# A change to a kernel

A Trainium2 kernel in Tile for eight cores. Each change is traced through the code before it is run; then its result is given, and at the end why.

## The inputs

From the reference program:

~~~python
kernel_name = 'mk_adj_ffn_d1_adj_r2_12a894'
_drawn_inputs = setup_float32
def setup_float32(seed: int=0):
    np.random.seed(seed)
    _w = jnp.asarray
    def _rec_inputs():
        import jax
        import jax.numpy as jnp
        _gk = jax.random.key(0)
        x = -0.0005207 + 1.001 * jax.random.normal(jax.random.fold_in(_gk, 1), (4096, 128), jnp.float32)
        _a = jax.random.bernoulli(jax.random.fold_in(_gk, 2), 0.00195312, (4096, 4096))
        _af = _a.astype(jnp.float32)
        adj = _af
        return (x, adj)
    x, adj = _rec_inputs()
    def _L0_gnn_setup():
        import jax, jax.numpy as jnp
        import numpy as np
        N, M, D = (4096, 4096, 128)
        GAMMA = 0.1
        NEG = -9000000000000000.0
        XAVIER_GAIN = 1.414
        key = jax.random.key(0)
        k1, k2, k3, k4, k5 = jax.random.split(key, 5)
        input1 = jax.random.normal(k1, (N, D), dtype=jnp.float32)
        input2 = jax.random.normal(k2, (M, D), dtype=jnp.float32)
        adj = (jax.random.uniform(k3, (N, M)) < 0.004).astype(jnp.float32)
        std = XAVIER_GAIN * float(np.sqrt(2.0 / (D + 1)))
        a1 = jax.random.normal(k4, (D, 1), dtype=jnp.float32) * std
        a2 = jax.random.normal(k5, (D, 1), dtype=jnp.float32) * std
        return {'input1': input1, 'input2': input2, 'adj': adj, 'a1': a1, 'a2': a2}
    _L0_gnn_all = _L0_gnn_setup()
    _L0_gnn_in = {k: v for k, v in _L0_gnn_all.items() if k in ('input2', 'a1', 'a2')}
    del _L0_gnn_all
    def _L0_ffn_setup():
        import jax, jax.numpy as jnp
        import numpy as np
        IN_CH = 128
        OUT_CH = 128
        key = jax.random.key(0)
        kx, kw, kb = jax.random.split(key, 3)
        x = jax.random.normal(kx, (8, 2048, IN_CH), dtype=jnp.float32)
        bound = 1.0 / np.sqrt(IN_CH)
        weight = jax.random.uniform(kw, (OUT_CH, IN_CH), dtype=jnp.float32, minval=-bound, maxval=bound)
        bias = jax.random.uniform(kb, (OUT_CH,), dtype=jnp.float32, minval=-bound, maxval=bound)
        return {'x': x, 'weight': weight, 'bias': bias}
    _L0_ffn_all = _L0_ffn_setup()
    _L0_ffn_in = {k: v for k, v in _L0_ffn_all.items() if k in ('weight', 'bias')}
    del _L0_ffn_all
    return {'x': x, 'adj': adj, 'L0_gnn_input2': _L0_gnn_in['input2'], 'L0_gnn_a1': _L0_gnn_in['a1'], 'L0_gnn_a2': _L0_gnn_in['a2'], 'L0_ffn_weight': _L0_ffn_in['weight'], 'L0_ffn_bias': _L0_ffn_in['bias']}
def setup_float32(seed=0):
    import zlib
    import numpy as np
    out = dict(_drawn_inputs(seed))
    spreads = {}
    factors = {'L0_ffn_bias': 3.466}
    for name, (base, spread) in spreads.items():
        noise = np.random.default_rng([zlib.crc32(name.encode()), seed]).standard_normal(out[name].shape)
        drawn = base * np.exp(spread * noise) if base else spread * noise
        out[name] = jnp.asarray(drawn.astype(out[name].dtype))
    for name, factor in factors.items():
        out[name] = (out[name] * factor).astype(out[name].dtype)
    return out
def setup_inputs():
    return {k: jnp.asarray(v).astype(jnp.bfloat16) for k, v in setup_float32(0).items()}
~~~

## The kernel

This version passes the check below.

~~~python
import math
import concourse.bass as bass
import concourse.tile as tile
from concourse import mybir
from concourse.masks import make_identity
BF = mybir.dt.bfloat16
F32 = mybir.dt.float32
I32 = mybir.dt.int32
ALU = mybir.AluOpType
ACT = mybir.ActivationFunctionType
AX = mybir.AxisListType
ET = mybir.EngineType
PSUM = bass.MemoryType.PSUM
N_IT = 4
N_JT = 32
LOG_SCALE = 72.0 * math.log(2.0)
LN_EPS = 1e-5
T_LIMIT = 20.0
RHO_LIMIT = 2.0 ** 25
NEG_BIG = -3.0e38
DEN_TINY = 2.0 ** -110
SETS = (range(0, 7), range(7, 10), range(10, 12), range(12, 14), range(14, 16), range(16, 19), range(19, 23), range(23, 32))
D1, P1, A1, A3, D2, P2, A2, D3 = SETS
X_HI, X_LO = 1.109375, 1.0 / 0.9 - 1.109375
CUT = 16
def input_shard_spec():
    return {
        "x": (("core_a", "core_b", "hbm"), None),
        "adj": (("core_a", "core_b", "hbm"), None),
    }
def kernel(tc, ins, outs):
    nc = tc.nc
    x, adj, vin = ins["x"], ins["adj"], ins["L0_gnn_input2"]
    a1, a2, wf, bias = ins["L0_gnn_a1"], ins["L0_gnn_a2"], ins["L0_ffn_weight"], ins["L0_ffn_bias"]
    out = outs[0]
    with (
        tc.tile_pool(name="const", bufs=1) as cp,
        tc.tile_pool(name="big", bufs=1) as bp,
        tc.tile_pool(name="work", bufs=2) as wp,
        tc.tile_pool(name="dram", bufs=1, space=bass.MemoryType.DRAM) as dp,
        tc.tile_pool(name="tp", bufs=2, space=PSUM) as tpp,
        tc.tile_pool(name="acc", bufs=1, space=PSUM) as accp,
        tc.tile_pool(name="misc", bufs=1, space=PSUM) as mp,
        tc.manual_schedule(engines={ET.PE, ET.DVE, ET.Activation, ET.SP, ET.Pool}),
    ):
        nc.scalar.preload_act_table_set("natural_log_exp_and_others")
        xs = cp.tile([128, N_IT, 128], BF, name="xs")
        nc.sync.dma_start(out=xs[:], in_=x[:, :].rearrange("(t p) d -> p t d", p=128))
        a1s = cp.tile([128, 1], BF, name="a1s")
        a2s = cp.tile([128, 1], BF, name="a2s")
        nc.scalar.dma_start(out=a1s[:], in_=a1[:, :])
        nc.scalar.dma_start(out=a2s[:], in_=a2[:, :])
        ws = cp.tile([128, 128], BF, name="ws")
        nc.scalar.dma_start(out=ws[:], in_=wf[:, :])
        bs = cp.tile([1, 128], BF, name="bs")
        nc.scalar.dma_start(out=bs[:], in_=bias[:].rearrange("(a d) -> a d", a=1))
        vT = [bp.tile([128, 1, 2048], BF, name=f"vT{h}") for h in range(2)]
        for h in range(2):
            nc.sync.dma_start_transpose(out=vT[h][:], in_=vin[h * 2048:(h + 1) * 2048, :])
        PIECES = {it: ((0, CUT), (CUT, N_JT)) for it in range(N_IT)}
        aTt = {}
        for h in range(2):
            for it in range(N_IT):
                lo, hi = PIECES[it][h]
                aTt[it, lo] = bp.tile([128, hi - lo, 128], BF, name=f"aT{it}_{lo}")
                nc.sync.dma_start_transpose(out=aTt[it, lo][:], in_=adj[it * 128:(it + 1) * 128, lo * 128:hi * 128])
        def aT(it, lo, hi):
            for a, b in PIECES[it]:
                if a <= lo and hi <= b:
                    return aTt[it, a][:, lo - a:hi - a, :]
        warm = cp.tile([128, 128], BF, name="warm")
        nc.vector.memset(warm[:], -1.0)
        ones = cp.tile([128, 512], BF, name="ones")
        nc.vector.memset(ones[:], 1.0)
        nls = cp.tile([128, 1], F32, name="nls")
        nc.vector.memset(nls[:], -LOG_SCALE)
        epsc = cp.tile([128, 1], F32, name="epsc")
        nc.vector.memset(epsc[:], LN_EPS)
        epsz = cp.tile([128, 1], F32, name="epsz")
        nc.vector.memset(epsz[:], LN_EPS / 0.81)
        rb = cp.tile([128, 1], F32, name="rb")
        nc.vector.memset(rb[:], 40.0 * math.log(2.0) - math.log(9.0))
        tinyd = cp.tile([128, 1], F32, name="tinyd")
        nc.vector.memset(tinyd[:], DEN_TINY * 2.0 ** 40)
        ident = cp.tile([128, 128], BF, name="ident")
        make_identity(nc, ident[:])
        identf = cp.tile([128, 128], F32, name="identf")
        make_identity(nc, identf[:])
        idx = cp.tile([128, 2, 128], BF, name="idx")
        nc.vector.tensor_scalar(out=idx[:, 0, :], in0=ident[:], scalar1=X_HI, scalar2=None, op0=ALU.mult)
        nc.vector.tensor_scalar(out=idx[:, 1, :], in0=ident[:], scalar1=X_LO, scalar2=None, op0=ALU.mult)
        va = []
        for g in range(4):
            vg = bp.tile([128, 8, 130], BF, name=f"va{g}")
            nc.gpsimd.memset(vg[:, :, 128:130], 1.0)
            va.append(vg)
        wm = accp.tile([128, 512], F32, name="wm", tag="acc2")
        def spin(n):
            for _ in range(n):
                nc.tensor.matmul(wm[:, 0:128], lhsT=warm[:], rhs=warm[:], start=True, stop=True)
        spin(21)
        ea = cp.tile([128, N_JT], F32, name="ea")
        eb = cp.tile([128, N_JT], F32, name="eb")
        t_all = cp.tile([128, N_JT], F32, name="t_all")
        t2 = cp.tile([128, N_JT], F32, name="t2")
        tps = mp.tile([128, 512], F32, name="tps", tag="m")
        tvs, accs = {}, {}
        def v_cols(jt):
            return vT[jt // 16][:, 0, (jt % 16) * 128:(jt % 16) * 128 + 128]
        def v_dot(g):
            for jt in range(g * 8, g * 8 + 8):
                nc.tensor.matmul(tps[:, jt:jt + 1], lhsT=v_cols(jt), rhs=a2s[:],
                                 start=(jt == 0), stop=(jt % 8 == 7), skip_group_check=True)
        def v_back(g, bs=range(8)):
            if g not in tvs:
                tvs[g] = tpp.tile([128, 1024], BF, name="tv", tag="tp")
            for b in bs:
                nc.tensor.transpose(tvs[g][:, b * 128:(b + 1) * 128], v_cols(g * 8 + b), ident[:])
        def v_aug(g, eng=None):
            src = tvs[g][:].rearrange("p (b d) -> p b d", b=8)
            if eng is None:
                nc.scalar.activation(va[g][:, :, 0:128], src, ACT.Copy)
            else:
                eng.tensor_copy(out=va[g][:, :, 0:128], in_=src)
        def v_exp(lo, hi):
            hs = slice(lo, hi)
            nc.scalar.activation(ea[:, hs], tps[:, hs], ACT.Exp, bias=nls[:])
            nc.scalar.activation(eb[:, hs], tps[:, hs], ACT.Exp, bias=nls[:], scale=0.2)
        aggs, atts = {}, {}
        def product(it, jts, lhs, dst, first, last):
            for jt in jts:
                nc.tensor.matmul(dst, lhsT=lhs(jt), rhs=va[jt // 8][:, jt % 8, 0:129],
                                 start=(first and jt == 0), stop=(last and jt == N_JT - 1), skip_group_check=True)
        LO, HI = range(0, CUT), range(CUT, N_JT)
        def resid(it):
            t = accp.tile([128, 512], F32, name=f"acc{it}", tag=f"acc{it}")
            aggs[it] = t[:, 0:129]
            if it < N_IT - 1:
                atts[it] = t[:, 256:385]
            else:
                atts[it] = mp.tile([128, 512], F32, name="att", tag="m")[:, 0:129]
            for h in range(2):
                nc.tensor.matmul(aggs[it][:, 0:128], lhsT=idx[:, h, :], rhs=xs[:, it, :], start=(h == 0), stop=False,
                                 skip_group_check=True)
        def agg(it, jts):
            product(it, jts, lambda jt: aT(it, jt, jt + 1)[:, 0, :], aggs[it], False, True)
        st = cp.tile([128, N_IT, 6], F32, name="st")
        mv = cp.tile([128, N_IT, 2], F32, name="mv")
        rs = cp.tile([128, N_IT], F32, name="rs")
        sc = cp.tile([128, 2, N_IT], F32, name="sc")
        sb = cp.tile([128, 2, N_IT], BF, name="sb")
        xT = cp.tile([128, 512], BF, name="xT")
        rho = cp.tile([128, 512], BF, name="rho")
        chk = cp.tile([128, 2], F32, name="chk")
        xmb = cp.tile([128, N_IT, 128], F32, name="xmb")
        us = [bp.tile([128, len(r), 512], BF, name=f"u{r[0]}") for r in SETS]
        def u(jt):
            for r, t in zip(SETS, us):
                if jt in r:
                    return t[:, jt - r[0], :]
        def upper(eng, jts):
            for jt in jts:
                eng.tensor_scalar(out=u(jt), in0=rho[:], scalar1=ea[:, jt:jt + 1], scalar2=eb[:, jt:jt + 1],
                                  op0=ALU.mult, op1=ALU.max)
        def upper_act(jts):
            lrs = [wp.tile([128, 512], F32, name="lr", bufs=4) for _ in jts]
            for jt, lr in zip(jts, lrs):
                nc.scalar.activation(lr[:], sp[:], ACT.Relu, bias=t_all[:, jt:jt + 1])
            for jt, lr in zip(jts, lrs):
                nc.scalar.activation(u(jt), lr[:], ACT.Exp, scale=0.8, bias=t2[:, jt:jt + 1])
        misc = accp.tile([128, 512], F32, name="misc", tag="acc3")
        bb = cp.tile([128, 128], F32, name="bb")
        wT = cp.tile([128, 128], BF, name="wT")
        tx = tpp.tile([128, 1024], BF, name="tx", tag="tp")
        for t in range(N_IT):
            nc.tensor.transpose(tx[:, t * 128:(t + 1) * 128], xs[:, t, :], ident[:])
        nc.tensor.matmul(misc[:, 260:261], lhsT=warm[:], rhs=a1s[:], start=True, stop=True)
        for t in range(N_IT):
            nc.vector.bn_stats(out=st[:, t, :], in_=xs[:, t, :])
        for t in range(N_IT):
            nc.vector.bn_aggr(out=mv[:, t, :], in_=st[:, t, :])
        nc.scalar.activation(xT[:], tx[:, 0:512], ACT.Copy)
        nc.scalar.activation(rs[:], mv[:, :, 1], ACT.Ln, bias=epsc[:])
        nc.scalar.activation(rs[:], rs[:], ACT.Exp, scale=-0.5)
        spin(7)
        for t in range(N_IT):
            nc.tensor.matmul(misc[:, 256 + t:257 + t], lhsT=xT[:, t * 128:(t + 1) * 128], rhs=a1s[:], start=True, stop=True)
        spin(6)
        wst = cp.tile([128, 1], F32, name="wst")
        wc = cp.tile([128, 128], BF, name="wc")
        nc.scalar.activation(wc[:], ws[:], ACT.Copy, scale=1.0 / 128.0, accum_out=wst[:])
        nc.gpsimd.tensor_scalar(out=wc[:], in0=ws[:], scalar1=wst[:], scalar2=None, op0=ALU.subtract)
        nc.vector.scalar_tensor_tensor(out=sc[:, 0, :], in0=mv[:, :, 0], scalar=misc[:, 260:261], in1=misc[:, 256:260],
                                       op0=ALU.mult, op1=ALU.add)
        nc.vector.tensor_tensor(out=sc[:, 1, :], in0=sc[:, 0, :], in1=rs[:], op=ALU.mult)
        nc.vector.tensor_tensor(out=sb[:, 0, :], in0=sc[:, 0, :], in1=rs[:], op=ALU.mult)
        nc.vector.tensor_tensor(out=sb[:, 1, :], in0=sc[:, 1, :], in1=sb[:, 0, :], op=ALU.subtract)
        v_dot(0)
        v_back(0)
        v_exp(0, 8)
        sp = mp.tile([128, 512], F32, name="sp", tag="sp")
        for h in range(2):
            for t in range(N_IT):
                nc.tensor.matmul(sp[:, t * 128:(t + 1) * 128], lhsT=sb[:, h, t:t + 1].broadcast_to([128, 128]),
                                 rhs=ident[:], start=(h == 0 and t == 0), stop=(h == 1), skip_group_check=True)
        v_dot(1)
        nc.tensor.matmul(misc[:, 128:256], lhsT=ones[0:1, 0:128], rhs=bs[:], start=True, stop=True)
        v_aug(0, nc.vector)
        v_back(1)
        nc.scalar.activation(rho[:], sp[:], ACT.Exp, scale=0.8, accum_out=chk[:, 0:1])
        nc.scalar.activation(bb[:], misc[:, 128:256], ACT.Copy)
        v_aug(1)
        v_dot(2)
        v_dot(3)
        okc = cp.tile([128, 1], BF, name="okc")
        okr = cp.tile([128, 1], F32, name="okr")
        flag = cp.tile([1, 1], I32, name="flag")
        upper(nc.vector, range(0, 1))
        nc.vector.tensor_scalar(out=okr[:], in0=chk[:, 0:1], scalar1=RHO_LIMIT, scalar2=None, op0=ALU.is_le)
        upper(nc.vector, range(1, 2))
        nc.vector.tensor_reduce(out=chk[:, 1:2], in_=tps[:, 0:N_JT], axis=AX.X, op=ALU.max, apply_absolute_value=True)
        upper(nc.vector, range(2, 3))
        nc.vector.scalar_tensor_tensor(out=okc[:], in0=chk[:, 1:2], scalar=T_LIMIT, in1=okr[:],
                                       op0=ALU.is_le, op1=ALU.mult)
        v_exp(8, 32)
        nc.scalar.activation(t_all[:], tps[:, 0:N_JT], ACT.Copy)
        for it in range(3):
            resid(it)
        v_back(2)
        nc.tensor.matmul(misc[0:1, 0:1], lhsT=okc[:], rhs=ones[:, 0:1], start=True, stop=True)
        v_back(3)
        upper(nc.gpsimd, P1)
        upper(nc.gpsimd, P2)
        upper(nc.vector, range(3, 4))
        nc.vector.tensor_scalar(out=flag[:], in0=misc[0:1, 0:1], scalar1=127.5, scalar2=None, op0=ALU.is_lt)
        nc.vector.tensor_scalar(out=t2[:], in0=t_all[:], scalar1=0.2, scalar2=-LOG_SCALE, op0=ALU.mult, op1=ALU.add)
        upper(nc.vector, D1[4:])
        upper_act(A1)
        upper_act(A3)
        agg(0, LO)
        v_aug(2)
        v_aug(3)
        upper_act(A2[:2])
        upper_act(A2[2:])
        unsafe = nc.values_load(flag[0:1, 0:1], engines=[ET.DVE, ET.SP, ET.Activation], min_val=0, max_val=1)
        with tc.If(unsafe > 0):
            t_dram = dp.tile([4096], F32, name="t_dram")
            m_dram = dp.tile([512], F32, name="m_dram")
            with tc.tile_pool(name="slow", bufs=1) as fp:
                nc.sync.dma_start(out=t_dram[:].rearrange("(c p) -> p c", p=128), in_=t_all[:])
                s_bc = fp.tile([128, 512], F32, name="s_bc")
                nc.scalar.activation(s_bc[:], sp[:], ACT.Copy)
                t_bc = fp.tile([128, 1024], F32, name="t_bc")
                rows = fp.tile([128, 1024], BF, name="rows")
                pen = fp.tile([128, 1024], F32, name="pen")
                mt = fp.tile([128, N_IT, 4], F32, name="mt")
                for g in range(4):
                    gs = slice(g * 1024, (g + 1) * 1024)
                    nc.sync.dma_start(out=t_bc[:], in_=t_dram[gs].rearrange("(a n) -> a n", a=1).broadcast_to([128, 1024]))
                    for it in range(N_IT):
                        nc.sync.dma_start(out=rows[:], in_=adj[it * 128:(it + 1) * 128, gs])
                        nc.vector.tensor_scalar(out=pen[:], in0=rows[:], scalar1=0.0, scalar2=NEG_BIG,
                                                op0=ALU.is_le, op1=ALU.mult)
                        nc.vector.tensor_tensor(out=pen[:], in0=pen[:], in1=t_bc[:], op=ALU.add)
                        nc.vector.tensor_reduce(out=mt[:, it, g:g + 1], in_=pen[:], axis=AX.X, op=ALU.max)
                mt2 = fp.tile([128, N_IT], F32, name="mt2")
                nc.vector.tensor_reduce(out=mt2[:], in_=mt[:], axis=AX.X, op=ALU.max)
                nc.sync.dma_start(out=m_dram[:].rearrange("(t p) -> p t", p=128), in_=mt2[:])
                m = fp.tile([128, 512], F32, name="m")
                nc.sync.dma_start(out=m[:], in_=m_dram[:].rearrange("(a n) -> a n", a=1).broadcast_to([128, 512]))
                nc.vector.tensor_tensor(out=m[:], in0=m[:], in1=s_bc[:], op=ALU.add)
                nc.vector.scalar_tensor_tensor(out=m[:], in0=m[:], scalar=0.2, in1=m[:], op0=ALU.mult, op1=ALU.max)
                for jt in range(N_JT):
                    z = fp.tile([128, 512], F32, name="z")
                    nc.vector.tensor_scalar(out=z[:], in0=s_bc[:], scalar1=t_all[:, jt:jt + 1], scalar2=None, op0=ALU.add)
                    nc.vector.scalar_tensor_tensor(out=z[:], in0=z[:], scalar=0.2, in1=z[:], op0=ALU.mult, op1=ALU.max)
                    nc.vector.tensor_tensor(out=z[:], in0=z[:], in1=m[:], op=ALU.subtract)
                    nc.vector.tensor_scalar(out=z[:], in0=z[:], scalar1=0.0, scalar2=-200.0, op0=ALU.min, op1=ALU.max)
                    nc.scalar.activation(z[:], z[:], ACT.Exp, bias=nls[:])
                    nc.vector.tensor_copy(out=u(jt), in_=z[:])
        mine = bp.tile([128, N_IT, 128], BF, name="mine")
        every = bp.tile([128, N_IT, 1024], BF, name="every")
        w = [bp.tile([128, N_JT, 128], BF, name=f"w{it}") for it in range(N_IT)]
        def wts(it, r):
            lo, hi = r[0], r[-1] + 1
            for rr, t in zip(SETS, us):
                if lo in rr:
                    nc.vector.tensor_tensor(out=w[it][:, lo:hi, :], in0=aT(it, lo, hi),
                                            in1=t[:, lo - rr[0]:hi - rr[0], it * 128:(it + 1) * 128], op=ALU.min)
        def att(it, jts):
            product(it, jts, lambda jt: w[it][:, jt, :], atts[it], it == N_IT - 1, True)
        def step(it, r):
            wts(it, r)
            att(it, r)
        def upper_safe(r):
            with tc.If(unsafe == 0):
                upper(nc.vector, r)
        qs, nds, zs, rss, svs, zTs, zps = {}, {}, {}, {}, {}, {}, {}
        incs = []
        def epi_c(it, fast=False):
            q = qs[it] = wp.tile([128, 1], F32, name="q", bufs=4)
            den = atts[it][:, 128:129]
            if fast:
                nc.vector.tensor_scalar(out=q[:], in0=den, scalar1=DEN_TINY, scalar2=9.0, op0=ALU.max, op1=ALU.mult)
            else:
                nc.scalar.activation(q[:], den, ACT.Ln, bias=tinyd[:], scale=2.0 ** 40)
                nc.scalar.activation(q[:], q[:], ACT.Exp, scale=-1.0, bias=rb[:])
        def epi_i(it):
            nc.vector.reciprocal(out=qs[it][:], in_=qs[it][:])
        def epi_n(it, eng):
            nds[it] = wp.tile([128, 128], F32, name="nd", bufs=4)
            if eng is nc.vector:
                nc.vector.tensor_scalar(out=nds[it][:], in0=atts[it][:, 0:128], scalar1=qs[it][:], scalar2=None,
                                        op0=ALU.mult)
            else:
                nc.scalar.activation(nds[it][:], atts[it][:, 0:128], ACT.Copy, scale=qs[it][:])
        def epi_z(it):
            z = zs[it] = wp.tile([128, 128], F32, name="z", bufs=4)
            nc.vector.scalar_tensor_tensor(out=z[:], in0=nds[it][:], scalar=aggs[it][:, 128:129],
                                           in1=aggs[it][:, 0:128], op0=ALU.mult, op1=ALU.add)
        def epi_xa(it, eng):
            if eng is nc.scalar:
                nc.scalar.activation(xmb[:, it, :], zs[it][:], ACT.Copy, scale=0.9)
            else:
                eng.tensor_scalar(out=xmb[:, it, :], in0=zs[it][:], scalar1=0.9, scalar2=None, op0=ALU.mult)
        def epi_x(it):
            nc.gpsimd.tensor_tensor(out=xmb[:, it, :], in0=bb[:], in1=xmb[:, it, :], op=ALU.add)
        def epi_bn(it):
            svs[it] = wp.tile([128, 8], F32, name="sv", bufs=4)
            nc.vector.bn_stats(out=svs[it][:, 0:6], in_=zs[it][:])
        def epi_ag(it):
            nc.vector.bn_aggr(out=svs[it][:, 6:8], in_=svs[it][:, 0:6])
        def epi_t(it):
            t = tpp.tile([128, 512], F32, name="zT", tag="tp")
            nc.tensor.transpose(t[:, 0:128], zs[it][:], identf[:])
            zps[it] = t
        def epi_e(it, eng):
            zTs[it] = wp.tile([128, 128], BF, name="zTs", bufs=4)
            if eng is nc.vector:
                nc.vector.tensor_copy(out=zTs[it][:], in_=zps[it][:, 0:128])
            else:
                nc.scalar.activation(zTs[it][:], zps[it][:, 0:128], ACT.Copy)
        def epi_r(it):
            r = rss[it] = wp.tile([128, 1], F32, name="rr", bufs=4)
            nc.scalar.activation(r[:], svs[it][:, 7:8], ACT.Ln, bias=epsz[:])
            nc.scalar.activation(r[:], r[:], ACT.Exp, scale=-0.5)
        def epi_f(it):
            nc.tensor.matmul(aggs[it][:, 0:128], lhsT=zTs[it][:], rhs=wT[:], start=True, stop=True)
        upper_safe(D3[2:])
        wts(0, D1[:3])
        agg(1, LO[8:])
        resid(3)
        agg(1, LO[:8])
        wts(1, A1)
        wts(1, D1)
        wts(2, D1)
        wts(1, A3)
        upper_safe(D2)
        wts(0, A1)
        att(0, D1[:3])
        wts(0, A3)
        att(1, A1)
        wts(3, D2)
        wts(1, P1)
        wts(3, D1)
        agg(2, LO[8:])
        agg(2, LO[:8])
        att(1, D1)
        att(1, A3)
        wts(0, D1[3:])
        att(2, D1)
        agg(3, LO[8:])
        agg(3, LO[:8])
        att(1, P1)
        wts(2, D2)
        tw = tpp.tile([128, 1024], BF, name="tw", tag="tp")
        nc.tensor.transpose(tw[:, 0:128], wc[:], ident[:])
        nc.scalar.activation(wT[:], tw[:, 0:128], ACT.Copy)
        att(3, D1)
        wts(2, A3)
        wts(0, D2)
        att(0, A3)
        att(0, D1[3:])
        wts(3, A3)
        wts(2, A1)
        att(2, A3)
        agg(0, HI[:8])
        wts(0, P1)
        upper_safe(D3[:2])
        att(2, A1)
        att(2, D2)
        wts(0, D3)
        att(0, D2)
        att(0, A1)
        wts(1, P2)
        att(0, P1)
        with tc.collective(replica_groups=[list(range(8))], shared_outs=[every[:]], sems=N_IT) as cc:
            def epi_o(it):
                nc.vector.scalar_tensor_tensor(out=mine[:, it, :], in0=aggs[it][:, 0:128], scalar=rss[it][:],
                                               in1=xmb[:, it, :], op0=ALU.mult, op1=ALU.add)
            def epi_b(it):
                incs.append(cc.remote_dma_broadcast_einops(every[:, it], mine[:, it], remote_sem=cc.sems[it],
                                                           repeat="R (a b) f -> S (R a) (b f)", sizes={"a": 16, "b": 8}))
            agg(0, HI[8:])
            wts(1, D2)
            att(3, D2)
            agg(1, HI[8:])
            wts(0, P2)
            wts(1, A2)
            wts(0, A2)
            att(0, D3)
            att(0, P2)
            att(1, A2)
            att(0, A2)
            wts(1, D3)
            agg(1, HI[:8])
            epi_c(0)
            wts(2, A2)
            att(3, A3)
            att(1, P2)
            epi_n(0, nc.scalar)
            wts(2, P1)
            att(1, D2)
            wts(2, D3)
            epi_z(0)
            wts(2, P2)
            att(2, A2)
            att(2, P1)
            att(1, D3)
            epi_c(1)
            epi_bn(0)
            epi_t(0)
            epi_e(0, nc.scalar)
            agg(2, HI[:8])
            epi_xa(0, nc.scalar)
            wts(3, P1)
            att(2, D3)
            epi_f(0)
            wts(3, A2)
            att(2, P2)
            epi_ag(0)
            agg(2, HI[8:])
            wts(3, D3)
            epi_n(1, nc.scalar)
            epi_x(0)
            att(3, P1)
            epi_r(0)
            wts(3, A1)
            epi_z(1)
            epi_o(0)
            epi_c(2)
            epi_bn(1)
            epi_t(1)
            epi_ag(1)
            att(3, A2)
            att(3, D3)
            att(3, A1)
            epi_e(1, nc.scalar)
            epi_f(1)
            wts(3, P2)
            epi_n(2, nc.scalar)
            att(3, P2)
            epi_z(2)
            epi_b(0)
            agg(3, HI[:8])
            epi_xa(1, nc.gpsimd)
            epi_x(1)
            epi_bn(2)
            epi_c(3, True)
            epi_r(1)
            epi_i(3)
            epi_n(3, nc.scalar)
            agg(3, HI[8:])
            epi_t(2)
            epi_ag(2)
            epi_xa(2, nc.gpsimd)
            epi_r(2)
            epi_o(1)
            epi_b(1)
            epi_z(3)
            epi_x(2)
            epi_t(3)
            epi_e(2, nc.scalar)
            epi_bn(3)
            epi_xa(3, nc.vector)
            epi_e(3, nc.scalar)
            epi_f(2)
            epi_ag(3)
            epi_r(3)
            epi_o(2)
            epi_x(3)
            epi_f(3)
            epi_o(3)
            epi_b(2)
            epi_b(3)
            for it in range(N_IT):
                cc.wait_inc(cc.sems[it], incs[it], acquire=[every[:, it]])
                nc.sync.dma_start(out=out[:, :].rearrange("(r t a b) d -> t r a (b d)", r=8, a=16, b=8)[it],
                                  in_=every[:, it])
~~~

## The check

Each version is built for the chip and then run in the instruction-level simulator with its race detector on. The run must end, and the outputs must be finite and agree with the reference within bounds. A version can fail by a data race, a semaphore race, a deadlock, NaN or inf, wrong values, a read of memory that it has not written, or a refusal by the build. The simulator fills memory that was never written with NaN and refuses most reads of bytes that still belong to an earlier tile. Tile gives a tile its slot at its first write; tiles of one tag take their slots in the order in which the code first writes them, while other ready work may be reordered; a deadlock over slots is found when the kernel is built.

## Change 1, to the kernel above

~~~diff
--- before.py
+++ after.py
@@ -281,11 +281,11 @@
         mine = bp.tile([128, N_IT, 128], BF, name="mine")
         every = bp.tile([128, N_IT, 1024], BF, name="every")
         w = [bp.tile([128, N_JT, 128], BF, name=f"w{it}") for it in range(N_IT)]
-        def wts(it, r):
+        def wts(it, r, eng=nc.vector):
             lo, hi = r[0], r[-1] + 1
             for rr, t in zip(SETS, us):
                 if lo in rr:
-                    nc.vector.tensor_tensor(out=w[it][:, lo:hi, :], in0=aT(it, lo, hi),
+                    eng.tensor_tensor(out=w[it][:, lo:hi, :], in0=aT(it, lo, hi),
                                             in1=t[:, lo - rr[0]:hi - rr[0], it * 128:(it + 1) * 128], op=ALU.min)
         def att(it, jts):
             product(it, jts, lambda jt: w[it][:, jt, :], atts[it], it == N_IT - 1, True)
@@ -381,7 +381,7 @@
         wts(0, D2)
         att(0, A3)
         att(0, D1[3:])
-        wts(3, A3)
+        wts(3, A3, nc.gpsimd)
         wts(2, A1)
         att(2, A3)
         agg(0, HI[:8])
~~~

### Trace

1. Hunk one: `wts` gains a parameter `eng=nc.vector`, and its `tensor_tensor` goes through `eng`; output `w[it][:, lo:hi, :]`, inputs `aT(it, lo, hi)` and a slice of a tile of `us`, op `ALU.min`. Hunk two: `wts(3, A3)` becomes `wts(3, A3, nc.gpsimd)`. No pool, tag, PSUM bank or semaphore is named.

2. Which calls change? The default is bound at definition, where `nc` is already `tc.nc`, so every two-argument `wts` call still issues on the Vector queue. `step` also calls with two arguments. Only the A3 call for `it = 3` moves.

3. Shapes for that call. SETS gives D1 = 0..6, P1 = 7..9, A1 = 10..11, A3 = 12..13. So `lo, hi = 12, 14`. The loop `if lo in rr` matches only `range(12, 14)`, tile `u12` of shape [128, 2, 512]. The slice is `t[:, 0:2, 384:512]`, [128, 2, 128]. `aT(3, 12, 14)` matches piece (0, 16) and yields `aTt[3, 0][:, 12:14, :]`, [128, 2, 128]. The output `w[3][:, 12:14, :]` has the same shape. All indices stay inside their tiles.

4. Is the instruction legal on the Pool engine? Memory first: `w`, `aTt` and `us` all come from `bp`, an SBUF pool, so the rule that GpSimd cannot reach PSUM is not touched. The op is an elementwise two-input min in bf16. The kernel already issues `nc.gpsimd.tensor_tensor` with `ALU.add` in `epi_x`, and `nc.gpsimd.tensor_scalar` with `ALU.max` in `upper(nc.gpsimd, P1)`. Min on Pool's `tensor_tensor` is not itself in the passing code. The Trainium skill's GPSIMD page lists elementwise add/mul/max as slower there rather than impossible, and names no refusal of min; the min of two bf16 values is exact, so the values match those of the Vector engine. A small doubt stays over the opcode, not over the data.

5. Who writes the inputs? `aTt[3, 0]` comes from the SP transpose DMA; Pool now needs its own wait on that DMA, where before Vector had it. `u(12)`, `u(13)` are written by `upper_act(A3)` on Activation, second loop. Under the `unsafe` branch they are overwritten by `nc.vector.tensor_copy(out=u(jt), in_=z[:])`. Tile tracks accesses per tile and emits the cross-engine semaphores, so the RAW edges to Activation, SP and Vector follow the new engine.

6. Does the `If` matter? `values_load` lists `engines=[ET.DVE, ET.SP, ET.Activation]`; Pool is absent, so a Pool instruction inside `tc.If(unsafe > 0)` would lack the register. The moved call stands after `upper_safe(D2)` and before `upper_safe(D3[:2])`, both closed `with` blocks. `wts(3, A3, nc.gpsimd)` lies outside any `If`, so Pool needs no value of `unsafe`. A write of `u` inside a skipped `If` must still signal Pool; the passing code already has PE read `w` and Activation write beside such branches. PE, likewise absent from the engine list, does not read `u` directly, so a Pool consumer of a conditional Vector write is new. Tile schedules the `If` as one unit and keeps dependencies across it; no printed line shows that failing.

7. Who reads the output? `att(3, A3)` runs as `product(3, 12..13, ...)` with lhsT `w[3][:, jt, :]`, placed later, after `epi_c(0)`. PE waits on Pool instead of Vector. Other `wts(3, ...)` writes go to disjoint columns: D2 16..18, D1 0..6, P1 7..9, A2, D3, A1 10..11, P2. Could Vector and Pool write the same bytes? No; 12..13 is written once.

8. Pool's queue order. Before it, among others: `memset`s, `wc` subtraction, `upper(nc.gpsimd, P1)`, `upper(nc.gpsimd, P2)`. After it: `epi_x(0)`, `epi_xa(1, nc.gpsimd)` and so on. Could a cycle form? The new instruction needs `u12`, which needs Activation work on `sp` and `t_all`, both earlier; none of that needs later Pool work. P1 and P2 precede it and need only `rho`, `ea`, `eb`. `att(3, A3)` on PE follows by program position, so the waits all point backward.

9. Broadcasts. Their issuing engine is not printed; if on Pool, `epi_b(0)` comes far later than this write. `mine` is untouched.

10. Shared port: the Trainium skill's SBUF page gives an exclusive lock between Vector and GpSimd, a stall for the later one, never a wrong result. Different cores of Pool each handle their own partitions, and this op reads nothing that Pool wrote just before (u12 is Activation's).

11. Weighing: no failing line was found. The riskiest access is Pool's read of `u12` after the branch, closed by Tile's tracked dependency on `upper_act(A3)` and the conditional copy. The remaining doubt is min on Pool at build. Forecast: passes.

Verdict before the run: it passes the check (chance of passing: 77 in 100).

### Result

The version was refused by the build.

~~~text
AssertionError: tensor_tensor on nc.gpsimd: min with in0 dt.bfloat16, in1 dt.bfloat16 and out dt.bfloat16 has no Pool-engine datapath: with a floating-point out the Pool engine runs only pow, or add, subtract and mult on floating-point inputs (neuron-cc: NCC_IBIR766 "the Pool engine only supports pow/add/subtract/mult for float TensorTensor", or NCC_IXCG966 / NCC_IXCG083 when in0 is a 32- or 64-bit integer); use nc.vector.tensor_tensor
~~~

## Trying a fix

The build refuses `min` in a `tensor_tensor` on `nc.gpsimd` with `in0`, `in1` and `out` all bfloat16: with a floating-point `out`, Pool runs only pow, or add, subtract and mult. `wts(3, A3, nc.gpsimd)` sets it off, since `wts` passes `op=ALU.min` to every engine; it is the only Pool call of `wts`. The repair needs an allowed op with equal values. `mult` gives them: `adj` is exactly 0 or 1, and min(0, u) = 0·u and min(1, u) = 1·u wherever u is finite and 0 <= u <= 1. On the safe path u stays below about 2^25 · e^20 · 2^-72, under 2^-18; the slow path rewrites it to at most 2^-72. Choosing the op by engine keeps the call on Pool and the Vector calls unchanged.

~~~diff
--- before.py
+++ after.py
@@ -287,5 +287,6 @@
                 if lo in rr:
                     eng.tensor_tensor(out=w[it][:, lo:hi, :], in0=aT(it, lo, hi),
-                                            in1=t[:, lo - rr[0]:hi - rr[0], it * 128:(it + 1) * 128], op=ALU.min)
+                                            in1=t[:, lo - rr[0]:hi - rr[0], it * 128:(it + 1) * 128],
+                                            op=ALU.min if eng is nc.vector else ALU.mult)
         def att(it, jts):
             product(it, jts, lambda jt: w[it][:, jt, :], atts[it], it == N_IT - 1, True)
~~~

The Pool call now carries `ALU.mult`, which the message lists for floating-point inputs, so the refusal should go. The values stay exact, because each product is zero or u itself. No tile, count or queue position changes. The refusal may have hidden a fault in Pool's new dependency on `u12`, written by Activation and conditionally by Vector inside the `If`; Tile should order that. This risk is small beside the closed opcode fault. Chance of passing: 87 in 100.

The patched version passed the check.

The run confirms that the build takes the bf16 product on Pool and that the outputs stay within bounds; the patched version was not run on a chip. The patch cures the fault for the check and keeps `wts(3, A3, nc.gpsimd)` on Pool. It gives up `min` there: the product equals it for `adj` of 0 or 1 and `u` from 0 to 1, but not in general. An `op` argument at that call would serve as well.

## Why change 1 failed

The rule that decides the case comes from the message: on Pool, a `tensor_tensor` with a floating-point output has a short list of arithmetic operations, and minimum is not among them. Before the change every `wts` call went to `nc.vector`, which takes minimum, so the list never applied. The build stops at this instruction, before any question of order or data arises.

On a chip. The build refuses this version, so no program exists and nothing reaches a chip.

The trace in hindsight. Step 4 went wrong. It noted that "Min on Pool's `tensor_tensor` is not itself in the passing code" and then leaned on "names no refusal of min", which is no proof that Pool takes it. Its two precedents do not carry over: `epi_x` uses `ALU.add`, and `upper(nc.gpsimd, P1)` uses `ALU.max` in a `tensor_scalar`, a different instruction. The GPSIMD page's table row on elementwise add, mul and max is advice on engine choice, not a list of legal Pool operations.

The printed code gave a hint, not a proof: every other Pool `tensor_tensor` in the kernel is an add, while min appears only through `nc.vector`. The exact rule is known from the message.

Step 11 kept "min on Pool at build" as the remaining doubt but called the read of `u12` the riskiest access. The patched version keeps that read on Pool and passes, so the doubt over the opcode was the one that counted.

The ranges and shapes in step 3 recount correctly. Step 7 gives D2 as 16..18, which is false: by SETS, D2 is `range(14, 16)`, so 14..15, and 16..18 is P2. Columns 12..13 are still disjoint from the other writes, so its conclusion stands.

To carry over. When a change moves a `tensor_tensor` to the Pool engine, check the ALU operation together with the input and output dtypes for that same instruction: by the message, with a floating-point output only pow, or add, subtract and mult on floating-point inputs, are accepted. Another operation, or `tensor_scalar`, on the same engine is no precedent.
